# A change to a kernel

A Trainium2 kernel in raw Bass. Each change is traced through the code before it is run; then its result is given, and at the end why.

## The inputs

From the reference program:

~~~python
kernel_name = 'mk_conv_preact_d4_conv_nchw256_r2_c52a7f'
~~~

The reference program's inputs, by name, type and shape:

~~~text
x: float32 [16, 128, 32, 32]
L0_conv_w_off: float32 [3, 128, 3, 3]
L0_conv_b_off: float32 [3]
L0_conv_w_dw: float32 [128, 1, 3, 3]
L0_conv_w_pw: float32 [128, 128, 1, 1]
L1_conv_off_w: float32 [18, 128, 3, 3]
L1_conv_off_b: float32 [18]
L1_conv_mod_w: float32 [9, 128, 3, 3]
L1_conv_mod_b: float32 [9]
L1_conv_w: float32 [128, 128, 3, 3]
L1_conv_b: float32 [128]
L2_conv_weight: float32 [128, 128, 3, 3]
L2_conv_bias: float32 [128]
L2_conv_r_matrix: float32 [128, 128, 3, 3]
L3_conv_proj_in_w: float32 [128, 128]
L3_conv_proj_in_b: float32 [128]
L3_conv_hk_dw_w: float32 [64, 1, 1, 7]
L3_conv_hk_dw_b: float32 [64]
L3_conv_hk_pw_w: float32 [40, 64]
L3_conv_hk_pw_b: float32 [40]
L3_conv_vk_dw_w: float32 [64, 1, 7, 1]
L3_conv_vk_dw_b: float32 [64]
L3_conv_vk_pw_w: float32 [40, 64]
L3_conv_vk_pw_b: float32 [40]
L3_conv_cb_w1: float32 [32, 64]
L3_conv_cb_b1: float32 [32]
L3_conv_cb_w2: float32 [64, 32]
L3_conv_cb_b2: float32 [64]
L3_conv_proj_out_w: float32 [128, 128]
L3_conv_proj_out_b: float32 [128]
~~~

## The kernel

This version passes the check below. Parts that the changes do not touch are left out, as marked.

~~~python
from contextlib import ExitStack
import concourse.bass as bass
from concourse import mybir
F32 = mybir.dt.float32
I32 = mybir.dt.int32
ALU = mybir.AluOpType
ACT = mybir.ActivationFunctionType
AX = mybir.AxisListType
C = 128
H = W = 32
N = H * W
HALF = 512
PAD = 2
PW = W + 2 * PAD
TILES = 8
STRIPS = 4
SW = W // STRIPS
K9 = 9
GROUP = 4
EPS = 1e-5
BR, BC = 10, 12
BLK = BR * BC
C2 = 64
TAPS = 5
LPAD = 3
LW = W + 2 * LPAD
V_B1, V_B2, V_BIN1, V_BIN2, V_BCB1, V_BCB2, V_BOUT, V_DWHB, V_DWVB = range(9)
V_DWH, V_DWV = 9, 16
V_KHB, V_KVB = 23, 28
V_DW0 = 33
V_N = 42
T_IOTA = 0
T_GAVG = T_IOTA + 32
T_ONES = T_GAVG + C
T_BLK = T_ONES + C
T_LIN = T_BLK + C
T_POS = T_LIN + 2 * TILES
T_EY = T_POS + 2 * TILES * K9
T_EX = T_EY + BR
T_SEL = T_EX + K9 * BC
T_ORG = T_SEL + 32
TAB_N = T_ORG + 2 * TILES
NEAR0, NEAR = 2.0, 1.0
EARLY, LATE = 6, 9
DVE_STEPS = 109
START_STEPS = 30
class Signal:
    def __init__(self, sem, per_pass, start=1):
        self.sem, self.per_pass, self.start = sem, per_pass, start
    def at(self, i, n):
        assert self.start or n
        return i * self.per_pass + n + self.start
class Own:
    def __init__(self, eng, steps, i):
        self.eng, self.steps, self.i, self.n = eng, steps, i, 0
    def finished(self, n):
        self.eng.wait_ge(self.steps.sem, self.steps.at(self.i, n))
    def step(self, ins):
        ins.then_inc(self.steps.sem, 1)
        self.n += 1
    def settle(self):
        self.eng.wait_ge(self.steps.sem, self.steps.at(self.i, self.n))
def conv_preact_kernel(nc, x_d, ident_d, tab_d, vec_d, offb_d, w0off_d, w0dw_pw_d, w1off_d, w1_d, w2_d, r2_d,
                       win_d, win2T_d, cb1T_d, cb2T_d, kh_d, kv_d, woT_d, out_d):
    PASSES = x_d.shape[0] // 2
    with ExitStack() as ctx:
        def sb(name, shape, dt=F32):
            return ctx.enter_context(nc.sbuf_tensor(name, shape, dt))
        def sem(name):
            return ctx.enter_context(nc.semaphore(name))
        signals = []
        def signal(name, per_pass):
            signals.append(Signal(sem(name), per_pass))
            return signals[-1]
# ... lines 75 to 83 left out
        w2 = sb("w2", [C, K9, C])
# ... lines 85 to 93 left out
        xin = [sb(f"xin{s}", [C, N]) for s in range(2)]
        x = [sb(f"x{s}", [C, N]) for s in range(2)]
        yout = [sb(f"yout{s}", [C, N]) for s in range(2)]
        xn = [sb(f"xn{s}", [C, PW, PW]) for s in range(2)]
        img = [sb(f"img{s}", [C, PW, PW]) for s in range(2)]
        gst = [sb(f"gst{s}", [C, 24]) for s in range(2)]
        om = [sb(f"om{s}", [C, 3, TILES, K9]) for s in range(2)]
        om0 = [sb(f"om0{s}", [C, 3, TILES]) for s in range(2)]
        mk = [sb(f"mk{s}", [C, TILES * K9]) for s in range(2)]
        xT = [sb(f"xT{s}", [C, TILES, C]) for s in range(2)]
# ... lines 104 to 107 left out
        neg_half = sb("neg_half", [C, 1])
        GTs = sb("GTs", [C, 2, N])
        GT = [GTs[:, b, :] for b in range(2)]
# ... lines 111 to 125 left out
        xc = sb("xc", [C, N])
        xm = q_strips[1]
        at = sb("at", [C, N])
        wss = sb("wss", [C, C])
        wo2 = xT[0][:, 0:2, :]
        st3 = sb("st3", [C, 5])
        ps = [ctx.enter_context(nc.psum_tensor(f"ps{b}", [C, HALF], F32)) for b in range(2)]
        psO = [ctx.enter_context(nc.psum_tensor(f"psO{b}", [C, 2, HALF], F32)) for b in range(2)]
        psT = ctx.enter_context(nc.psum_tensor("psT", [C, 2, HALF], F32))
        iota32 = tab[:, T_IOTA:T_IOTA + 32]
        gavg = tab[:, T_GAVG:T_GAVG + C]
        ones = tab[:, T_ONES:T_ONES + C]
        blk64 = tab[:, T_BLK:T_BLK + C]
# ... lines 139 to 150 left out
        stats_ready = signal("stats_ready", 8)
        group_ready = signal("group_ready", 8)
        var_ready = signal("var_ready", 8)
        rstd_ready = signal("rstd_ready", 8)
        affine_ready = signal("affine_ready", 8)
        xn_ready = signal("xn_ready", 8)
# ... lines 157 to 176 left out
        G_OWN = 1 + K9 * 4
# ... lines 178 to 186 left out
        STEPS = TILES * 3
        POOL_AT = (6, 10, 14, 18)
        N_OWN = 7
# ... lines 190 to 197 left out
        def first_step(layer, s):
            return (2 * TILES + STEPS * s) if layer else TILES * s
        P_X2, P_U, P_XC = 1, 3, 5
        P_MEAN = 7
        P_KERN = 9
        P_GATE = P_KERN + 4 * TAPS
        P_OUT = P_GATE + 2
# ... lines 205 to 207 left out
        l3_wss = signal("l3_wss", 1)
# ... lines 209 to 212 left out
        start_own = signal("start_own", START_STEPS)
        def inner(t):
            return t[:, PAD:PAD + H, PAD:PAD + W]
        def bank(m):
            return psO[(m - 1) // 2 % 2][:, (m - 1) % 2, :]
        def tiled(t, b):
            return t[:, :, 16 * b:16 * b + 16].rearrange("p r (j c) -> p j r c", c=SW)
        def wait_apart(eng, *waits):
            for signal, value in waits:
                eng.wait_ge(signal.sem, value)
            eng.sem_inc(passed[eng], 1)
        block = ctx.enter_context(nc.Block())
        @block.sync
        def _(sp):
            for s in range(2):
                sp.dma_start(xin[s][:], x_d[s, :, :]).then_inc(x_landed[s].sem, 16)
            for dst, src in ((tab, tab_d), (vec, vec_d), (w0off, w0off_d), (offb, offb_d), (pwT, w0dw_pw_d),
                             (ident, ident_d)):
                sp.dma_start(dst[:], src).then_inc(early_landed, 16)
            sp.dma_start(w2[:], w2_d).then_inc(w2_landed, 16)
            sp.dma_start(samp[:, 0:2, :].rearrange("p a b -> p (a b)")[:, 0:K9 * C], r2_d).then_inc(w2_landed, 16)
            for dst, src in ((w1off, w1off_d), (win, win_d), (win2T, win2T_d), (cb1T, cb1T_d), (cb2T, cb2T_d), (w1, w1_d),
                             (kh_w, kh_d), (kv_w, kv_d), (woT, woT_d)):
                sp.dma_start(dst[:], src).then_inc(late_landed, 16)
            def store(i, s):
                sp.wait_ge(y_ready.sem, y_ready.at(i, s + 1))
                sp.dma_start(out_d[2 * i + s, :, :], yout[s][:]).then_inc(y_stored[s].sem, 16)
            if PASSES > 1:
                with sp.Fori(0, PASSES - 1) as i:
                    for s in range(2):
                        sp.wait_ge(added.sem, added.at(i, s + 1))
                        sp.dma_start(xin[s][:], x_d[2 * i + 2 + s, :, :]).then_inc(x_landed[s].sem, 16)
                    for s in range(2):
                        store(i, s)
                    for s in range(2):
                        sp.wait_ge(y_stored[s].sem, y_stored[s].at(i, 16))
                        sp.sem_inc(yout_free.sem, 1)
            for s in range(2):
                store(PASSES - 1, s)
            for s in range(2):
                sp.wait_ge(y_stored[s].sem, y_stored[s].at(PASSES - 1, 16))
        @block.gpsimd
        def _(pool):
            for each in signals:
                pool.sem_inc(each.sem, each.start)
            for t in (xn[0], xn[1], img[0], img[1], x2p, ahp, u3):
                nc.gpsimd.memset(t[:], 0.0).then_inc(borders_zero, 1)
            nc.gpsimd.memset(neg_half[:], -0.5).then_inc(borders_zero, 1)
            pool.wait_ge(borders_zero, 8)
            with pool.Fori(0, PASSES) as i:
                for n in range(8):
                    g = gst[n % 2]
                    pool.wait_ge(var_ready.sem, var_ready.at(i, n + 1))
                    nc.gpsimd.tensor_tensor(out=g[:, 18:19], in0=g[:, 17:18], in1=neg_half[:],
                                            op=ALU.pow).then_inc(rstd_ready.sem, 1)
        @block.tensor
        def _(pe):
            mm = nc.tensor.matmul
            pe.wait_ge(early_landed, EARLY * 16)
            def group_mean(i, n):
                pe.wait_ge(stats_ready.sem, stats_ready.at(i, n + 1))
                mm(ps[n % 2][:, 0:2], gavg, gst[n % 2][:, 12:14], start=True, stop=True).then_inc(group_ready.sem, 1)
            def offset_parts(n, src, w):
                dst = psO[n % 2] if n >= 2 else psT
                for h in range(2):
                    for k in range(K9):
                        g = k % 4
                        last = mm(dst[32 * g:32 * g + 32, h, :], w[:, k, :], window(src)(h, k),
                                  start=(k < 4), stop=(k >= K9 - 4), skip_group_check=True)
                last.then_inc(parts_product.sem, 1)
            def offsets(i, n, m):
                s = n % 2
                pe.wait_ge(parts_ready.sem, parts_ready.at(i, n + 1))
                for t in range(TILES):
                    last = mm(ps[s][:, 4 + m * t:4 + m * t + m], off_parts[s][:, C * t:C * t + C],
                              tab[:, T_SEL:T_SEL + m], start=True, stop=True)
                last.then_inc(offs_ready.sem, 1)
            def image_T(s, finished):
                for q in range(TILES):
                    last = nc.tensor.transpose(psT[:, q // 4, C * (q % 4):C * (q % 4) + C],
                                               q_strips[s][:, C * q:C * q + C], ident[:])
                last.then_inc(finished.sem, 1)
            def conv(dst, wgt, rhs, between={}):
                for h in range(2):
                    for k in range(K9):
                        if (h, k) in between:
                            between[h, k]()
                        last = mm(dst[:, h, :], wgt[:, k, :], rhs(h, k), start=(k == 0), stop=(k == K9 - 1))
                last.then_inc(conv_ready.sem, 1)
            def window(src):
                return lambda h, k: src[:, PAD + 16 * h + k // 3 - 1:PAD + 16 * h + k // 3 + 15,
                                        PAD + k % 3 - 1:PAD + k % 3 - 1 + W]
# ... lines 305 to 373 left out
            def far(i, n):
                pe.wait_ge(far_input.sem, far_input.at(i, n + 1))
                mm(ps[n % 2][:, 2:3], ones, flagf[n % 2][:, 0:1], start=True, stop=True).then_inc(far_count.sem, 1)
            def start_means(j):
                for s in range(2):
                    group_mean(j, s)
            def start_parts(j, s):
                pe.wait_ge(xn_ready.sem, xn_ready.at(j, s + 1))
                if s:
                    pe.wait_ge(parts_ready.sem, parts_ready.at(j, 1))
                offset_parts(s, xn[s], w0off)
            def start_offsets(j):
                for s in range(2):
                    offsets(j, s, 3)
            def start_far(j):
                for s in range(2):
                    far(j, s)
            def one_pass(i, more):
# ... lines 392 to 418 left out
                for s in range(2):
# ... lines 420 to 438 left out
                    def samples(h, k):
                        return samp[:, k, HALF * h:HALF * h + HALF]
# ... lines 441 to 444 left out
                    else:
                        pe.wait_ge(added.sem, added.at(i, 3))
                        conv(psO[0], w1, samples, {(0, 4): lambda: group_mean(i, 4)})
                pe.wait_ge(xn_ready.sem, xn_ready.at(i, 5))
                conv(psO[1], w2, window(xn[0]), {(0, 6): lambda: group_mean(i, 5)})
                pe.wait_ge(xn_ready.sem, xn_ready.at(i, 6))
                conv(psO[0], w2, window(xn[1]), {(0, 6): lambda: group_mean(i, 6)})
                group_mean(i, 7)
                pe.wait_ge(xn_ready.sem, xn_ready.at(i, 8))
                pe.wait_ge(added.sem, added.at(i, 6))
                def img_rows(s, h):
                    return xn[s][:, PAD + 16 * h:PAD + 16 * h + 16, PAD:PAD + W]
                def product(m):
                    if m > 4:
                        pe.wait_ge(l3_act.sem, l3_act.at(i, m - 4))
                    return bank(m)
# ... lines 461 to 465 left out
                for h in range(2):
# ... lines 467 to 469 left out
                    last.then_inc(l3_product.sem, 1)
                def half(m, h, lhsT, rhs):
                    mm(product(m), lhsT, rhs[:, HALF * h:HALF * h + HALF], start=True, stop=True)\
                        .then_inc(l3_product.sem, 1)
                if more:
                    start_means(i + 1)
                for h in range(2):
                    pe.wait_ge(l3_act.sem, l3_act.at(i, P_U + h))
                    half(P_XC + h, h, cb2T[:], u3)
# ... lines 479 to 490 left out
                if more:
                    start_far(i + 1)
                pe.wait_ge(l3_wss.sem, l3_wss.at(i, 1))
                for h in range(2):
                    half(P_GATE + h, h, wss[:], xc)
                pe.wait_ge(l3_maps.sem, l3_maps.at(i, 2))
                pe.wait_ge(l3_act.sem, l3_act.at(i, P_GATE + 1))
                for s in range(2):
                    for h in range(2):
                        hh = slice(HALF * h, HALF * h + HALF)
                        mm(psO[s][:, h, :], woT[:, s, 0, :], sm[:, hh], start=True, stop=False)
                        last = mm(psO[s][:, h, :], wo2[:, s, :], at[:, hh], start=False, stop=True)
                    last.then_inc(l3_product.sem, 1)
            start_means(0)
            start_parts(0, 0)
            start_parts(0, 1)
            start_offsets(0)
            start_far(0)
            pe.wait_ge(late_landed, LATE * 16)
            mm(psT[:, 0, 0:C2], win[:], cb1T[:], start=True, stop=True).then_inc(prep, 1)
            mm(psT[0:C2, 1, 0:1], cb1T[:], vec[0:C2, V_BIN1:V_BIN1 + 1], start=True, stop=True).then_inc(prep, 1)
            pe.wait_ge(weights_ready, 2)
            pe.wait_ge(borders_zero, 8)
# ... lines 514 to 518 left out
        def _(act):
            def copy(out, in_):
                return nc.scalar.activation(out, in_, ACT.Copy)
            def dense(i, base, GTt, Gdr, smp):
                for t in range(TILES):
                    act.wait_ge(GTt.sem, GTt.at(i, base + t + 1))
                    if t >= 2:
                        act.wait_ge(smp.sem, smp.at(i, base + t - 1))
                    else:
                        act.wait_ge(smp.sem, smp.at(i, base))
                    copy(Gd[t % 2][:].rearrange("p q c -> p (q c)"),
                         psT[:].rearrange("p b c -> p (b c)")).then_inc(Gdr.sem, 1)
            def wide_windows(whole):
                return bass.AP(whole.tensor, whole.offset, [whole.ap[0], [SW, STRIPS], [PW, PW], [1, BC]])
            def normalise(i, n):
                s = n % 2
                act.wait_ge(affine_ready.sem, affine_ready.at(i, n + 1))
                src = (xin if n < 2 else x)[s]
                nc.scalar.activation(inner(xn[s]), src[:].rearrange("p (r c) -> p r c", c=W), ACT.Identity,
                                     bias=gst[s][:, 20:21], scale=gst[s][:, 19:20]).then_inc(xn_ready.sem, 1)
            def parts(i, n):
                s = n % 2
                act.wait_ge(parts_product.sem, parts_product.at(i, n + 1))
                for b in range(2):
                    last = copy(off_parts[s].rearrange("p (j b r c) -> p j b r c", b=2, j=STRIPS, c=SW)[:, :, b],
                                (psO[s] if n >= 2 else psT)[:, b, :].rearrange("p (r j c) -> p j r c", j=STRIPS, c=SW))
                last.then_inc(parts_ready.sem, 1)
            def start_normalise(j):
                for s in range(2):
                    normalise(j, s)
            def start_parts(j, s):
                act.wait_ge(xn_ready.sem, xn_ready.at(j, s + 1))
                copy(strip12[s][:], wide_windows(xn[s][:])).then_inc(wide_ready.sem, 1)
                parts(j, s)
            def start_masks(j):
                for s in range(2):
                    act.wait_ge(om_ready.sem, om_ready.at(j, s + 1))
                    nc.scalar.activation(mk[s][:, 0:TILES], om0[s][:, 2, :], ACT.Sigmoid).then_inc(mask_ready.sem, 1)
            def one_pass(i, more):
# ... lines 558 to 628 left out
                        act.sem_inc(g_xT.sem, 1)
                        act.sem_inc(g_Gd.sem, K9 * TILES)
                        act.sem_inc(g_smp_sb.sem, K9)
                for n in range(4, 8):
                    normalise(i, n)
                for h in range(2):
                    act.wait_ge(l3_product.sem, l3_product.at(i, P_X2 + h))
                    nc.scalar.activation(x2p[:, 16 * h:16 * h + 16, LPAD:LPAD + W],
                                         bank(P_X2 + h).rearrange("p (r c) -> p r c", c=W),
                                         ACT.Identity, bias=vec[:, V_BIN2:V_BIN2 + 1]).then_inc(l3_act.sem, 1)
                for h in range(2):
                    act.wait_ge(l3_product.sem, l3_product.at(i, P_U + h))
                    nc.scalar.activation(u3[0:C2, HALF * h:HALF * h + HALF], bank(P_U + h)[0:C2], ACT.Relu,
                                         bias=bu[:]).then_inc(l3_act.sem, 1)
                for h in range(2):
                    act.wait_ge(l3_product.sem, l3_product.at(i, P_XC + h))
                    nc.scalar.activation(xc[:, HALF * h:HALF * h + HALF], bank(P_XC + h), ACT.Identity,
                                         bias=vec[:, V_BCB2:V_BCB2 + 1]).then_inc(l3_act.sem, 1)
                for h in range(2):
                    act.wait_ge(l3_product.sem, l3_product.at(i, P_MEAN + h))
                    copy(xm[:, HALF * h:HALF * h + HALF], bank(P_MEAN + h)).then_inc(l3_act.sem, 1)
                if more:
                    start_normalise(i + 1)
                for v in range(2):
                    for h in range(2):
                        for t in range(TAPS):
# ... lines 655 to 657 left out
                            nc.scalar.activation(kern[:, t, HALF * h:HALF * h + HALF], bank(m), ACT.Tanh,
                                                 bias=vec[:, b:b + 1]).then_inc(l3_act.sem, 1)
                        if more and v == 0:
                            start_parts(i + 1, h)
                if more:
                    start_masks(i + 1)
                for h in range(2):
                    act.wait_ge(l3_product.sem, l3_product.at(i, P_GATE + h))
                    nc.scalar.activation(sg[:, HALF * h:HALF * h + HALF], bank(P_GATE + h), ACT.Sigmoid)\
                        .then_inc(l3_act.sem, 1)
                act.wait_ge(l3_csum.sem, l3_csum.at(i, 1))
                nc.scalar.activation(st3[:, 2:3], st3[:, 1:2], ACT.Sigmoid, scale=1.0 / N).then_inc(l3_csig.sem, 1)
            act.wait_ge(borders_zero, 8)
            start_normalise(0)
            start_parts(0, 0)
            start_parts(0, 1)
            start_masks(0)
# ... lines 675 to 679 left out
        def _(dve):
            v_ = nc.vector
            dve.wait_ge(early_landed, EARLY * 16)
            def weights():
                for k in range(K9):
                    v_.tensor_scalar(w0[:, k, :], pwT[:], vec[:, V_DW0 + k:V_DW0 + k + 1], None, ALU.mult)
                dve.wait_ge(w2_landed, 32)
                n2 = K9 * C
                f2 = w2[:].rearrange("p k o -> p (k o)")
                flat = samp[:].rearrange("p a b -> p (a b)")
                r2, sgn, t2, neg = (flat[:, n * n2:(n + 1) * n2] for n in range(4))
                v_.tensor_scalar(sgn, f2, 0.0, None, ALU.is_gt)
                v_.tensor_scalar(neg, f2, 0.0, None, ALU.is_lt)
                v_.tensor_scalar(t2, r2, 0.5, 0.7, ALU.is_gt, ALU.mult).then_inc(prep_dve, 1)
                dve.wait_ge(prep_dve, 1)
                v_.tensor_tensor(sgn, sgn, neg, ALU.subtract)
                v_.tensor_scalar(r2, r2, 0.5, 0.175, ALU.is_lt, ALU.mult).then_inc(prep_dve, 1)
                dve.wait_ge(prep_dve, 2)
                v_.tensor_tensor(t2, t2, r2, ALU.add).then_inc(prep_dve, 1)
                dve.wait_ge(prep_dve, 3)
                v_.tensor_tensor(t2, t2, sgn, ALU.mult).then_inc(prep_dve, 1)
                dve.wait_ge(prep_dve, 4)
                v_.scalar_tensor_tensor(f2, f2, 0.5, t2, ALU.mult, ALU.add).then_inc(weights_ready, 1)
            def stats(own, n, src):
                g = gst[n % 2]
                for h in range(2):
                    own.step(v_.bn_stats(g[:, 6 * h:6 * h + 6], src[:, HALF * h:HALF * h + HALF]))
                wait_apart(dve, (own.steps, own.steps.at(own.i, own.n)))
                own.step(v_.bn_aggr(g[:, 12:14], g[:, 0:12]))
                own.settle()
                v_.scalar_tensor_tensor(g[:, 13:14], g[:, 12:13], g[:, 12:13], g[:, 13:14], ALU.mult, ALU.add)\
                    .then_inc(stats_ready.sem, 1)
            def affine(own, n):
                g = gst[n % 2]
                dve.wait_ge(group_ready.sem, group_ready.at(own.i, n + 1))
                own.step(v_.tensor_copy(g[:, 14:16], ps[n % 2][:, 0:2]))
                own.settle()
                own.step(v_.scalar_tensor_tensor(g[:, 16:17], g[:, 14:15], g[:, 14:15], g[:, 15:16],
                                                 ALU.mult, ALU.subtract))
                own.settle()
                v_.tensor_scalar(g[:, 17:18], g[:, 16:17], -1.0, EPS, ALU.mult, ALU.add)\
                    .then_inc(var_ready.sem, 1)
                dve.wait_ge(rstd_ready.sem, rstd_ready.at(own.i, n + 1))
                own.step(v_.tensor_scalar(g[:, 19:20], g[:, 18:19], 1.0 / 9 if n // 2 == 1 else 1.0, None, ALU.mult))
                own.settle()
                v_.tensor_scalar(g[:, 20:21], g[:, 14:15], g[:, 19:20], -1.0, ALU.mult, ALU.mult)\
                    .then_inc(affine_ready.sem, 1)
            def hats_dense(s, settle, step, uv, mask, gain):
                h = hat[s]
                step(v_.tensor_tensor(h[:], iota32.unsqueeze(1).broadcast_to((C, 2 * TILES, 32)),
                                      uv.broadcast_to((C, 2 * TILES, 32)), ALU.subtract))
                settle()
                step(v_.scalar_tensor_tensor(h[:], h[:], -1.0, h[:], ALU.mult, ALU.max))
                settle()
                step(v_.tensor_scalar(h[:], h[:], 1.0, 0.0, ALU.subtract, ALU.min))
                settle()
                step(v_.scalar_tensor_tensor(h[:, TILES:], h[:, TILES:], gain, mask.broadcast_to((C, TILES, 32)),
                                             ALU.mult, ALU.mult))
                settle()
            def dense(i_, base, s, GTr, GTt):
                for t in range(TILES):
                    dve.wait_ge(GTt.sem, GTt.at(i_, base + (t - 1 if t >= 2 else 0)))
                    v_.tensor_tensor(GT[t % 2].rearrange("p (j a b) -> p j a b", j=STRIPS, b=SW),
                                     hat[s][:, t, :].unsqueeze(1).unsqueeze(3).broadcast_to((C, STRIPS, H, SW)),
                                     hat[s][:, TILES + t, :].rearrange("p (j b) -> p j b", b=SW).unsqueeze(2)
                                     .broadcast_to((C, STRIPS, H, SW)), ALU.mult).then_inc(GTr.sem, 1)
            def far_flag(own, s, offsets, reach):
                own.step(v_.tensor_reduce(out=flagf[s][:, 1:2], in_=offsets,
                                          op=ALU.max, axis=AX.X, apply_absolute_value=True))
                own.settle()
                v_.tensor_scalar(flagf[s][:, 0:1], flagf[s][:, 1:2], reach, None, ALU.is_gt)\
                    .then_inc(far_input.sem, 1)
            def load_flag(i, n):
                dve.wait_ge(far_count.sem, far_count.at(i, n + 1))
                v_.tensor_copy(flag[n % 2][:], ps[n % 2][:, 2:3]).then_inc(far_ready.sem, 1)
            def block_copy(i, o, b):
                dve.wait_ge(n_blkp.sem, n_blkp.at(i, o + 1))
                if o >= 2:
                    dve.wait_ge(n_smp.sem, n_smp.at(i, o - 1))
                v_.tensor_copy(xblk[b][:].rearrange("p h c -> p (h c)"), psT[0:BLK, 1, 0:2 * C])\
                    .then_inc(n_blk.sem, 1)
            def tile_order(s, src):
                return v_.tensor_copy(q_strips[s][:].rearrange("p (j r c) -> p j r c", j=STRIPS, c=SW),
                                      inner(src).rearrange("p r (j c) -> p j r c", c=SW))
            def start_stats(own):
                for s in range(2):
                    dve.wait_ge(x_landed[s].sem, x_landed[s].at(own.i, 16))
                    stats(own, s, xin[s])
            def start_affine(own):
                for s in range(2):
                    affine(own, s)
            def start_offsets(own):
                for s in range(2):
                    dve.wait_ge(offs_ready.sem, offs_ready.at(own.i, s + 1))
                    v_.tensor_tensor(om0[s][:].rearrange("p g t -> p t g"),
                                     ps[s][:, 4:4 + 3 * TILES].rearrange("p (t g) -> p t g", g=3),
                                     offb[:, 27:30].unsqueeze(1).broadcast_to((C, TILES, 3)), ALU.add)\
                        .then_inc(om_ready.sem, 1)
                    dve.wait_ge(om_ready.sem, om_ready.at(own.i, s + 1))
                    far_flag(own, s, om0[s][:, 0:2, :].rearrange("p g t -> p (g t)"), NEAR0)
# ... lines 780 to 792 left out
            def one_pass(i, more):
                own = Own(dve, dve_own, i)
                nxt = Own(dve, start_own, i + 1)
                def pool3(s, part):
                    if part == 0:
                        dve.wait_ge(xn_ready.sem, xn_ready.at(i, 3 + s))
                    else:
                        own.settle()
# ... lines 801 to 810 left out
                for s in range(2):
                    wait_apart(dve, (far_ready, far_ready.at(i, s + 1)))
                    far = dve.value_load(flag[s][0:1, 0:1])
                    with dve.If(far > 0):
                        dve.wait_ge(xn_ready.sem, xn_ready.at(i, s + 1))
                        tile_order(s, xn[s]).then_inc(strips_ready.sem, 1)
                        dense(i, TILES * s, s, GT_ready, GTt_ready)
# ... lines 818 to 846 left out
                for s in range(2):
# ... lines 848 to 861 left out
                        def gstep(ins):
                            ins.then_inc(g_own.sem, 1)
                            count[0] += 1
                        def gsettle():
                            v = g_own.at(i, G_OWN * s + count[0])
                            dve.wait_ge(g_own.sem, v if tap[0] is None else v + tap[0] * 4)
# ... lines 868 to 887 left out
                    with dve.Else():
                        cnt = [0]
                        def nstep(ins):
                            ins.then_inc(n_own.sem, 1)
                            cnt[0] += 1
                        def nsettle():
                            dve.wait_ge(n_own.sem, n_own.at(i, N_OWN * s + cnt[0]))
                        TK = TILES * K9
# ... lines 896 to 917 left out
                        for n in range(STEPS + 1):
                            if n < STEPS:
# ... lines 920 to 924 left out
                                v_.tensor_tensor(GT1[n % 2][:].rearrange("p k (a b) -> p k a b", b=BC),
                                                 hy[:, t, three, :].unsqueeze(3).broadcast_to((C, 3, BR, BC)),
                                                 hx[:, t, three, :].unsqueeze(2).broadcast_to((C, 3, BR, BC)),
                                                 ALU.mult).then_inc(n_GT.sem, 1)
                            if n:
                                block_copy(i, first_step(1, s) + n - 1, (n - 1) % 2)
# ... lines 931 to 940 left out
                    dve.wait_ge(added.sem, added.at(i, 3 + s))
                    stats(own, 4 + s, x[s])
                    affine(own, 4 + s)
                for s in range(2):
                    dve.wait_ge(conv_ready.sem, conv_ready.at(i, 5 + s))
                    v_.scalar_tensor_tensor(x[s][:], psO[1 - s][:].rearrange("p b c -> p (b c)"),
                                            vec[:, V_B2:V_B2 + 1], x[s][:], ALU.add, ALU.add).then_inc(added.sem, 1)
                    dve.wait_ge(added.sem, added.at(i, 5 + s))
                    stats(own, 6 + s, x[s])
                    affine(own, 6 + s)
                if more:
                    start_stats(nxt)
                def rows3(t, h):
                    return t[:, HALF * h:HALF * h + HALF].rearrange("p (r c) -> p r c", c=W)
                for v in range(2):
# ... lines 956 to 958 left out
                    def shifted(t, d, h, v=v):
                        return t[:, 16 * h:16 * h + 16, d:d + W] if v == 0 else t[:, 16 * h + d:16 * h + d + 16, :]
                    done = [own.n, own.n]
                    for h, d in [(h, n - 3 * h) for n in range(10) for h in range(2) if 0 <= n - 3 * h < 7]:
# ... lines 963 to 976 left out
                            done[h] = own.n
                        else:
                            ins.then_inc(l3_dw.sem, 1)
                        if more and (v, h, d) == (0, 0, 6):
                            start_affine(nxt)
                    if more and v == 1:
                        start_offsets(nxt)
                    for h in range(2):
# ... lines 985 to 999 left out
                        def term(t):
                            if t in (0, 4):
                                own.finished(pair_done)
                            dve.wait_ge(l3_act.sem, l3_act.at(i, P_KERN + TAPS * (2 * v + h) + t))
                            own.step(v_.scalar_tensor_tensor(terms[t], taps[t], 0.5 if t in (0, 4) else 1.0,
                                                             rows3(kern[:, t, :], h), ALU.mult, ALU.mult))
                            done[t] = own.n
                        def add(t):
                            own.finished(max(done["sum"] if t > 1 else done[0], done[t]))
                            if t == 4 and v == 1:
                                own.step(v_.scalar_tensor_tensor(out, out, 1.0, terms[t], ALU.mult, ALU.add,
                                                                 accum_out=st3[:, 3 * h:3 * h + 1]))
                            else:
                                own.step(v_.tensor_tensor(out, out, terms[t], ALU.add))
                            done["sum"] = own.n
# ... lines 1015 to 1018 left out
                        own.settle()
                own.step(v_.tensor_tensor(st3[:, 4:5], st3[:, 0:1], st3[:, 3:4], ALU.add))
                own.settle()
                v_.tensor_scalar(wss[:], blk64, st3[:, 4:5], 1.0 / N, ALU.mult, ALU.mult).then_inc(l3_wss.sem, 1)
                dve.wait_ge(l3_act.sem, l3_act.at(i, P_MEAN + 1))
                v_.scalar_tensor_tensor(tmp3, at[:], 1.0, xm[:], ALU.mult, ALU.mult, accum_out=st3[:, 1:2])\
                    .then_inc(l3_csum.sem, 1)
                if more:
                    start_hats(nxt, 0)
                dve.wait_ge(l3_act.sem, l3_act.at(i, P_GATE + 1))
                v_.tensor_tensor(sm, sg, xc[:], ALU.mult).then_inc(l3_maps.sem, 1)
                dve.wait_ge(l3_csig.sem, l3_csig.at(i, 1))
                v_.tensor_scalar(wo2, woT[:, :, 1, :], st3[:, 2:3], None, ALU.mult).then_inc(l3_maps.sem, 1)
                if more:
                    start_hats(nxt, 1)
# ... lines 1034 to 1038 left out
                        .then_inc(y_ready.sem, 1)
                assert own.n == DVE_STEPS and nxt.n == (START_STEPS if more else 0), (own.n, nxt.n)
            first = Own(dve, start_own, 0)
            start_stats(first)
            start_affine(first)
            weights()
            start_offsets(first)
            for s in range(2):
# ... lines 1047 to 1061 left out
    row, col = p // SW, p % SW
# ... lines 1063 to 1084 left out
    both = lambda v: np.concatenate([v, v])
    taps = lambda w: np.ascontiguousarray(w.transpose(1, 2, 3, 0).reshape(w.shape[1], K9, w.shape[0]))
    def diagonal(w):
        z = np.zeros((2, w.shape[0], 2, w.shape[1]), np.float32)
        z[0, :, 0] = w
        z[1, :, 1] = w
        return z.reshape(2 * w.shape[0], 2 * w.shape[1])
    def output_weights(w):
        z = np.zeros((2, C2, 2, 2, C), np.float32)
        for s in range(2):
            for m in range(2):
                z[s, :, s, m] = w[C2 * m:C2 * m + C2]
        return z.reshape(C, 2, 2, C)
    def strip(w, b):
        heads = np.arange(C2) // (C2 // 8)
        ws = np.stack([diagonal(w[heads * TAPS + t].T) for t in range(TAPS)], 1)
        return np.ascontiguousarray(ws), np.stack([both(b[heads * TAPS + t]) for t in range(TAPS)], 1)
# ... lines 1102 to 1135 left out
        "w2": taps(a["L2_conv_weight"]),
# ... lines 1137 to 1145 left out
def kernel(**inputs):
    import numpy as np
    import concourse.bacc as bacc
    from concourse.bass_utils import run_bass_kernel_spmd
    arrays = {k: np.ascontiguousarray(v) for k, v in layout({k: np.asarray(v) for k, v in inputs.items()}).items()}
    nc = bacc.Bacc("TRN2", target_bir_lowering=False, num_devices=1)
    args = [nc.dram_tensor(f"in_{k}", v.shape, mybir.dt.from_np(v.dtype), kind="ExternalInput").ap()
            for k, v in arrays.items()]
    out = nc.dram_tensor("out", arrays["x"].shape, F32, kind="ExternalOutput").ap()
    conv_preact_kernel(nc, *args, out)
    r = run_bass_kernel_spmd(nc, [{f"in_{k}": v for k, v in arrays.items()}], core_ids=[0])
    return r.results[0]["out"].reshape(inputs["x"].shape)
~~~

## The check

Each version is built for the chip and then run in the instruction-level simulator with its race detector on. The run must end, and the outputs must be finite and agree with the reference within bounds. A version can fail by a data race, a semaphore race, a deadlock, NaN or inf, wrong values, a read of memory that it has not written, or a refusal by the build. The simulator fills memory that was never written with NaN and refuses most reads of bytes that still belong to an earlier tile. The race detector takes semaphore waits and drains, with what follows from them, as order. Queue order serves between TensorE's matmuls and transposes, except in the row-tile case below; on another engine it does not order a compute instruction's write after an earlier compute instruction's read, whatever the distance. It also counts as data races, when nothing orders them, two engines on one PSUM bank and 32-partition quadrant, reads included; two matmuls from different row tiles of one tiling mode into one bank and quadrant; and two Pool instructions in which different Q7 cores both read or both write the same 16 partitions, the cores being counted from each operand's start partition. A wait on an engine's compute instruction covers its earlier compute instructions. Most reads of SBUF or PSUM bytes last written under another tensor's name are refused, padding included.

## Change 1, to the kernel above

~~~diff
--- before.py
+++ after.py
@@ -96,7 +96,8 @@
         yout = [sb(f"yout{s}", [C, N]) for s in range(2)]
         xn = [sb(f"xn{s}", [C, PW, PW]) for s in range(2)]
         img = [sb(f"img{s}", [C, PW, PW]) for s in range(2)]
-        gst = [sb(f"gst{s}", [C, 24]) for s in range(2)]
+        gst = [sb(f"gst{s}", [C, 21]) for s in range(2)]
+        gst0 = [sb(f"gst0{s}", [C, 21]) for s in range(2)]
         om = [sb(f"om{s}", [C, 3, TILES, K9]) for s in range(2)]
         om0 = [sb(f"om0{s}", [C, 3, TILES]) for s in range(2)]
         mk = [sb(f"mk{s}", [C, TILES * K9]) for s in range(2)]
@@ -126,7 +127,7 @@
         xc = sb("xc", [C, N])
         xm = q_strips[1]
         at = sb("at", [C, N])
-        wss = sb("wss", [C, C])
+        wss = xT[0][:, 2, :]
         wo2 = xT[0][:, 0:2, :]
         st3 = sb("st3", [C, 5])
         ps = [ctx.enter_context(nc.psum_tensor(f"ps{b}", [C, HALF], F32)) for b in range(2)]
@@ -213,6 +214,12 @@
         start_own = signal("start_own", START_STEPS)
         def inner(t):
             return t[:, PAD:PAD + H, PAD:PAD + W]
+        def norm(n):
+            return (gst0 if n < 2 else gst)[n % 2]
+        def block0_norm(s, first):
+            return s if first else s - 2
+        def block3_norm(s, more):
+            return (8 if more else 6) + s
         def bank(m):
             return psO[(m - 1) // 2 % 2][:, (m - 1) % 2, :]
         def tiled(t, b):
@@ -259,24 +266,38 @@
                 nc.gpsimd.memset(t[:], 0.0).then_inc(borders_zero, 1)
             nc.gpsimd.memset(neg_half[:], -0.5).then_inc(borders_zero, 1)
             pool.wait_ge(borders_zero, 8)
-            with pool.Fori(0, PASSES) as i:
-                for n in range(8):
-                    g = gst[n % 2]
-                    pool.wait_ge(var_ready.sem, var_ready.at(i, n + 1))
-                    nc.gpsimd.tensor_tensor(out=g[:, 18:19], in0=g[:, 17:18], in1=neg_half[:],
-                                            op=ALU.pow).then_inc(rstd_ready.sem, 1)
+            def rsqrt(i, n):
+                g = norm(n)
+                pool.wait_ge(var_ready.sem, var_ready.at(i, n + 1))
+                nc.gpsimd.tensor_tensor(out=g[:, 18:19], in0=g[:, 17:18], in1=neg_half[:],
+                                        op=ALU.pow).then_inc(rstd_ready.sem, 1)
+            def one_pass(i, more):
+                for n in range(2, 6):
+                    rsqrt(i, n)
+                if more:
+                    for s in range(2):
+                        rsqrt(i + 1, block0_norm(s, False))
+                for s in range(2):
+                    rsqrt(i, block3_norm(s, more))
+            for s in range(2):
+                rsqrt(0, block0_norm(s, True))
+            if PASSES > 1:
+                with pool.Fori(0, PASSES - 1) as i:
+                    one_pass(i, True)
+            one_pass(PASSES - 1, False)
         @block.tensor
         def _(pe):
             mm = nc.tensor.matmul
             pe.wait_ge(early_landed, EARLY * 16)
             def group_mean(i, n):
                 pe.wait_ge(stats_ready.sem, stats_ready.at(i, n + 1))
-                mm(ps[n % 2][:, 0:2], gavg, gst[n % 2][:, 12:14], start=True, stop=True).then_inc(group_ready.sem, 1)
+                g = norm(n)
+                mm(ps[n % 2][:, 0:2], gavg, g[:, 12:14], start=True, stop=True).then_inc(group_ready.sem, 1)
             def offset_parts(n, src, w):
                 dst = psO[n % 2] if n >= 2 else psT
                 for h in range(2):
                     for k in range(K9):
-                        g = k % 4
+                        g = (K9 * h + k) % 4
                         last = mm(dst[32 * g:32 * g + 32, h, :], w[:, k, :], window(src)(h, k),
                                   start=(k < 4), stop=(k >= K9 - 4), skip_group_check=True)
                 last.then_inc(parts_product.sem, 1)
@@ -374,9 +395,9 @@
             def far(i, n):
                 pe.wait_ge(far_input.sem, far_input.at(i, n + 1))
                 mm(ps[n % 2][:, 2:3], ones, flagf[n % 2][:, 0:1], start=True, stop=True).then_inc(far_count.sem, 1)
-            def start_means(j):
-                for s in range(2):
-                    group_mean(j, s)
+            def start_means(j, first):
+                for s in range(2):
+                    group_mean(j, block0_norm(s, first))
             def start_parts(j, s):
                 pe.wait_ge(xn_ready.sem, xn_ready.at(j, s + 1))
                 if s:
@@ -446,10 +467,11 @@
                         pe.wait_ge(added.sem, added.at(i, 3))
                         conv(psO[0], w1, samples, {(0, 4): lambda: group_mean(i, 4)})
                 pe.wait_ge(xn_ready.sem, xn_ready.at(i, 5))
-                conv(psO[1], w2, window(xn[0]), {(0, 6): lambda: group_mean(i, 5)})
+                conv(psO[1], w2, window(xn[0]), {(0, 6): lambda: group_mean(i, 5),
+                                                 **({(1, 1): lambda: start_means(i + 1, False)} if more else {})})
                 pe.wait_ge(xn_ready.sem, xn_ready.at(i, 6))
-                conv(psO[0], w2, window(xn[1]), {(0, 6): lambda: group_mean(i, 6)})
-                group_mean(i, 7)
+                conv(psO[0], w2, window(xn[1]), {(0, 6): lambda: group_mean(i, block3_norm(0, more))})
+                group_mean(i, block3_norm(1, more))
                 pe.wait_ge(xn_ready.sem, xn_ready.at(i, 8))
                 pe.wait_ge(added.sem, added.at(i, 6))
                 def img_rows(s, h):
@@ -471,8 +493,6 @@
                 def half(m, h, lhsT, rhs):
                     mm(product(m), lhsT, rhs[:, HALF * h:HALF * h + HALF], start=True, stop=True)\
                         .then_inc(l3_product.sem, 1)
-                if more:
-                    start_means(i + 1)
                 for h in range(2):
                     pe.wait_ge(l3_act.sem, l3_act.at(i, P_U + h))
                     half(P_XC + h, h, cb2T[:], u3)
@@ -492,7 +512,7 @@
                     start_far(i + 1)
                 pe.wait_ge(l3_wss.sem, l3_wss.at(i, 1))
                 for h in range(2):
-                    half(P_GATE + h, h, wss[:], xc)
+                    half(P_GATE + h, h, wss, xc)
                 pe.wait_ge(l3_maps.sem, l3_maps.at(i, 2))
                 pe.wait_ge(l3_act.sem, l3_act.at(i, P_GATE + 1))
                 for s in range(2):
@@ -501,7 +521,7 @@
                         mm(psO[s][:, h, :], woT[:, s, 0, :], sm[:, hh], start=True, stop=False)
                         last = mm(psO[s][:, h, :], wo2[:, s, :], at[:, hh], start=False, stop=True)
                     last.then_inc(l3_product.sem, 1)
-            start_means(0)
+            start_means(0, True)
             start_parts(0, 0)
             start_parts(0, 1)
             start_offsets(0)
@@ -532,10 +552,11 @@
                 return bass.AP(whole.tensor, whole.offset, [whole.ap[0], [SW, STRIPS], [PW, PW], [1, BC]])
             def normalise(i, n):
                 s = n % 2
+                g = norm(n)
                 act.wait_ge(affine_ready.sem, affine_ready.at(i, n + 1))
                 src = (xin if n < 2 else x)[s]
                 nc.scalar.activation(inner(xn[s]), src[:].rearrange("p (r c) -> p r c", c=W), ACT.Identity,
-                                     bias=gst[s][:, 20:21], scale=gst[s][:, 19:20]).then_inc(xn_ready.sem, 1)
+                                     bias=g[:, 20:21], scale=g[:, 19:20]).then_inc(xn_ready.sem, 1)
             def parts(i, n):
                 s = n % 2
                 act.wait_ge(parts_product.sem, parts_product.at(i, n + 1))
@@ -543,9 +564,9 @@
                     last = copy(off_parts[s].rearrange("p (j b r c) -> p j b r c", b=2, j=STRIPS, c=SW)[:, :, b],
                                 (psO[s] if n >= 2 else psT)[:, b, :].rearrange("p (r j c) -> p j r c", j=STRIPS, c=SW))
                 last.then_inc(parts_ready.sem, 1)
-            def start_normalise(j):
-                for s in range(2):
-                    normalise(j, s)
+            def start_normalise(j, first):
+                for s in range(2):
+                    normalise(j, block0_norm(s, first))
             def start_parts(j, s):
                 act.wait_ge(xn_ready.sem, xn_ready.at(j, s + 1))
                 copy(strip12[s][:], wide_windows(xn[s][:])).then_inc(wide_ready.sem, 1)
@@ -629,7 +650,7 @@
                         act.sem_inc(g_xT.sem, 1)
                         act.sem_inc(g_Gd.sem, K9 * TILES)
                         act.sem_inc(g_smp_sb.sem, K9)
-                for n in range(4, 8):
+                for n in (4, 5, block3_norm(0, more), block3_norm(1, more)):
                     normalise(i, n)
                 for h in range(2):
                     act.wait_ge(l3_product.sem, l3_product.at(i, P_X2 + h))
@@ -648,7 +669,7 @@
                     act.wait_ge(l3_product.sem, l3_product.at(i, P_MEAN + h))
                     copy(xm[:, HALF * h:HALF * h + HALF], bank(P_MEAN + h)).then_inc(l3_act.sem, 1)
                 if more:
-                    start_normalise(i + 1)
+                    start_normalise(i + 1, False)
                 for v in range(2):
                     for h in range(2):
                         for t in range(TAPS):
@@ -668,7 +689,7 @@
                 act.wait_ge(l3_csum.sem, l3_csum.at(i, 1))
                 nc.scalar.activation(st3[:, 2:3], st3[:, 1:2], ACT.Sigmoid, scale=1.0 / N).then_inc(l3_csig.sem, 1)
             act.wait_ge(borders_zero, 8)
-            start_normalise(0)
+            start_normalise(0, True)
             start_parts(0, 0)
             start_parts(0, 1)
             start_masks(0)
@@ -701,7 +722,7 @@
                 dve.wait_ge(prep_dve, 4)
                 v_.scalar_tensor_tensor(f2, f2, 0.5, t2, ALU.mult, ALU.add).then_inc(weights_ready, 1)
             def stats(own, n, src):
-                g = gst[n % 2]
+                g = norm(n)
                 for h in range(2):
                     own.step(v_.bn_stats(g[:, 6 * h:6 * h + 6], src[:, HALF * h:HALF * h + HALF]))
                 wait_apart(dve, (own.steps, own.steps.at(own.i, own.n)))
@@ -710,7 +731,7 @@
                 v_.scalar_tensor_tensor(g[:, 13:14], g[:, 12:13], g[:, 12:13], g[:, 13:14], ALU.mult, ALU.add)\
                     .then_inc(stats_ready.sem, 1)
             def affine(own, n):
-                g = gst[n % 2]
+                g = norm(n)
                 dve.wait_ge(group_ready.sem, group_ready.at(own.i, n + 1))
                 own.step(v_.tensor_copy(g[:, 14:16], ps[n % 2][:, 0:2]))
                 own.settle()
@@ -761,13 +782,13 @@
             def tile_order(s, src):
                 return v_.tensor_copy(q_strips[s][:].rearrange("p (j r c) -> p j r c", j=STRIPS, c=SW),
                                       inner(src).rearrange("p r (j c) -> p j r c", c=SW))
-            def start_stats(own):
+            def start_stats(own, first):
                 for s in range(2):
                     dve.wait_ge(x_landed[s].sem, x_landed[s].at(own.i, 16))
-                    stats(own, s, xin[s])
-            def start_affine(own):
-                for s in range(2):
-                    affine(own, s)
+                    stats(own, block0_norm(s, first), xin[s])
+            def start_affine(own, first):
+                for s in range(2):
+                    affine(own, block0_norm(s, first))
             def start_offsets(own):
                 for s in range(2):
                     dve.wait_ge(offs_ready.sem, offs_ready.at(own.i, s + 1))
@@ -941,15 +962,16 @@
                     dve.wait_ge(added.sem, added.at(i, 3 + s))
                     stats(own, 4 + s, x[s])
                     affine(own, 4 + s)
+                if more:
+                    start_stats(nxt, False)
+                    start_affine(nxt, False)
                 for s in range(2):
                     dve.wait_ge(conv_ready.sem, conv_ready.at(i, 5 + s))
                     v_.scalar_tensor_tensor(x[s][:], psO[1 - s][:].rearrange("p b c -> p (b c)"),
                                             vec[:, V_B2:V_B2 + 1], x[s][:], ALU.add, ALU.add).then_inc(added.sem, 1)
                     dve.wait_ge(added.sem, added.at(i, 5 + s))
-                    stats(own, 6 + s, x[s])
-                    affine(own, 6 + s)
-                if more:
-                    start_stats(nxt)
+                    stats(own, block3_norm(s, more), x[s])
+                    affine(own, block3_norm(s, more))
                 def rows3(t, h):
                     return t[:, HALF * h:HALF * h + HALF].rearrange("p (r c) -> p r c", c=W)
                 for v in range(2):
@@ -977,8 +999,6 @@
                             done[h] = own.n
                         else:
                             ins.then_inc(l3_dw.sem, 1)
-                        if more and (v, h, d) == (0, 0, 6):
-                            start_affine(nxt)
                     if more and v == 1:
                         start_offsets(nxt)
                     for h in range(2):
@@ -1019,7 +1039,7 @@
                         own.settle()
                 own.step(v_.tensor_tensor(st3[:, 4:5], st3[:, 0:1], st3[:, 3:4], ALU.add))
                 own.settle()
-                v_.tensor_scalar(wss[:], blk64, st3[:, 4:5], 1.0 / N, ALU.mult, ALU.mult).then_inc(l3_wss.sem, 1)
+                v_.tensor_scalar(wss, blk64, st3[:, 4:5], 1.0 / N, ALU.mult, ALU.mult).then_inc(l3_wss.sem, 1)
                 dve.wait_ge(l3_act.sem, l3_act.at(i, P_MEAN + 1))
                 v_.scalar_tensor_tensor(tmp3, at[:], 1.0, xm[:], ALU.mult, ALU.mult, accum_out=st3[:, 1:2])\
                     .then_inc(l3_csum.sem, 1)
@@ -1039,8 +1059,8 @@
                         .then_inc(y_ready.sem, 1)
                 assert own.n == DVE_STEPS and nxt.n == (START_STEPS if more else 0), (own.n, nxt.n)
             first = Own(dve, start_own, 0)
-            start_stats(first)
-            start_affine(first)
+            start_stats(first, True)
+            start_affine(first, True)
             weights()
             start_offsets(first)
             for s in range(2):
~~~

### Trace

1. Hunks in diff order.
 - `gst` shrinks from 24 to 21 columns, and `gst0` is added (two tensors of 21 columns).
 - `wss` becomes `xT[0][:, 2, :]`.
 - `norm`, `block0_norm` and `block3_norm` choose the buffer and the running number.
 - Pool: the 8-count loop becomes `rsqrt` in the order 0,1 | 2..5, next block 0, block 3.
 - PE: `group_mean` uses `norm(n)`; `offset_parts` takes `g = (K9 * h + k) % 4`; `start_means(i + 1)` moves into the conv on `psO[1]` at (1,1); block 3 means are renumbered; the gate product uses the new `wss`.
 - ACT: `normalise` uses `norm`, with new numbers.
 - DVE: `stats` and `affine` use `norm`; `start_stats` and `start_affine` move to just before the block 3 loop; the `wss` write goes to the new place.

2. Numbers. `at(i, n) = 8i + n + 1` for these signals. With more passes to come, next block 0 is n = -2, -1 of pass i+1. `stats_ready.at(i+1, -1)` = 8i+8 and `at(i+1, 0)` = 8i+9, which are the seventh and eighth increments of pass i. Block 3 is n = 8, 9: `at(i, 9)` = 8i+10 and `at(i, 10)` = 8i+11. The next pass goes on at n = 2: `at(i+1, 3)` = 8i+12. For i = 0 this gives 2, 3 for the first block, 4..7 for n = 2..5, 8, 9 for next block 0, 10, 11 for block 3, then 12. The last pass uses 6, 7 for block 3 and ends at 8·PASSES+1. There is no gap or overlap. The assertion in `at` holds because start is 1.

3. Do all engines keep one order? DVE runs 4, 5, -2, -1, 8, 9. PE runs mean 4 in the w1 conv, 5 at (0,6), -2 and -1 at (1,1), 8 at (0,6) of the next conv, then 9. Pool runs 2..5, -2, -1, 8, 9. These agree. ACT differs: it normalises 4, 5, 8, 9 and only later -2, -1. Its wait for -2 is `affine_ready` ≥ 8i+8, already met by then. `xn_ready` is counted by ACT's own order, so block 3 remains its seventh and eighth increments and `xn_ready.at(i, 8)` still means block 3. `start_parts` waits `xn_ready.at(j, s + 1)`, which is next block 0. The counts match.

4. Buffers and gain. `norm(-2)` is `gst0[0]`, `norm(-1)` is `gst0[1]`, `norm(8)` is `gst[0]`. The gain test `n // 2 == 1` gives -1 for -2 and -1, and 4 for 8 and 9, so 1/9 remains for 2 and 3 only. The largest column used is 20:21, inside 21. Columns 0..13 come from `stats`, 14..17 and 19..20 from `affine`, 18 from Pool, each before its reader. The names "gst00" and "gst01" do not clash with "gst0" and "gst1". Space falls: 512 bytes of `wss` go, 2·84 come and 2·12 go.

5. Why must `gst0` be separate? Next block 0's scale and bias wait for `start_normalise` while block 3 goes through `gst`. `gst0` is rewritten only at the next pass's `start_stats`. By then DVE has consumed results that follow ACT's `xn_ready` for block 1, which cover the earlier block 0 reads of columns 19 and 20. For `gst`, `affine(8)` rewrites what ACT reads in normalise 4; DVE has waited `conv_ready.at(i, 5)`, and PE started that conv after `xn_ready.at(i, 5)`. Image 1 has the same chain with 6. The WAR cases are ordered.

6. Can the moved means deadlock? PE enters the `psO[1]` conv after normalise 4, supplies mean 5 at (0,6), then needs stats -2 and -1 at (1,1). DVE after affine 5 runs `start_stats`, needing only `x_landed`. SP issues those loads after `added.at(i, s + 1)`, long past. Both stats precede `start_affine`, which PE then serves. DVE next waits `conv_ready` 5, which PE reaches with nothing further from DVE. In the `psO[0]` conv, mean 8 needs stats 8, after `conv_ready` 5; mean 9 needs `conv_ready` 6, which that conv raises first. No cycle.

7. Banks `ps[0]` and `ps[1]`. Mean -2 writes `ps[0]` after stats -2, behind affine 4's copy, which was settled. Mean -1 writes `ps[1]` after affine 5's settled copy. Mean 8 follows affine -2's copy and mean 9 follows affine -1's. While DVE reads `ps[0]` for -2, PE may write `ps[1]`, a different bank. Later `offsets` on these banks waits `parts_ready`, which follows normalise and so every copy. No collision. The interposed matmul goes to another bank, so its `start=True` clears no bit of the open `psO[1]` group; the Trainium skill's PSUM page limits the clear to the output's own bank and quadrants.

8. `offset_parts`. h = 0 is unchanged. For h = 1, k = 0..3 give g = 1, 2, 3, 0, so each quadrant's first product has start. k = 5..8 give g = 2, 3, 0, 1, so each last one has stop. Taps are spread over different quadrants, but every quadrant's parts are summed together: the old assignment already put nine taps over four. All products span 128 rows, so these are column tiles. Banks h = 0 and 1 are separate. The result changes only in rounding.

9. `wss` in `xT[0]`. Row 2 does not meet `wo2` at rows 0:2. The DVE write precedes the gate reads by `l3_wss`. This pass's PE reads of `xT[0]` precede the block 1 conv, which DVE has consumed. The next pass's writers of `xT[0]` must already follow the `wo2` reads, issued by PE after the gate products; matmuls complete in program order per the TensorE page of the Trainium skill. The tensor name is the same for writer and reader. Other aliases in the lines left out cannot be judged.

10. Does ACT now overwrite `xn` too early? `start_normalise` is no longer held by the late affine. It still sits behind the wait for product `P_MEAN + 1`, covering PE's earlier img reads. The KERN products cannot all precede it: product 13 needs `l3_act` 9, after it, so that point never protected them. DVE's depthwise inputs are `x2p` and `ahp`. `xin` was loaded before `start_stats`. Closed on the printed lines.

11. Did the removed `start_affine` supply waits that the depthwise loop needed? Its settles covered earlier DVE work, but the last pass runs that loop without it and passes. Step counts stay: `nxt` performs the same stats, affine, offsets and hats steps in the same order, and `own` loses none.

12. Lines left out of `one_pass`, `near`, `dense` and `start_hats` do not decide any of the above, except possible aliases of `xT[0]` row 2. The riskiest new access is that `wss` write, ordered by `l3_wss` and by the later `wo2` reads. No fault was found, so the forecast is a pass.

Verdict before the run: it passes the check (chance of passing: 84 in 100).

### Result

The version passed the check.

## Why change 1 passed

A near version failed with a data race:

~~~text
PsumBankConflict: PSUM bank conflict (core 0): PE WRITE(ps0) and the earlier DVE READ(ps0) both use PSUM bank 0, partitions 0-31, and nothing orders them: the earlier instruction is DVE instruction #273 and engine PE is only synchronized with DVE instructions through #272.
Prior Instruction I-7531 : DVE TensorCopy wait:S[group_ready]>=R[DVE_tmp_7528] out=[dt.float32@gst00_set+14:[[21, 128], [1, 2]]] in=[dt.float32@ps0_set+510:[[512, 128], [1, 2]]]  update:S[start_own]++1
[cut]
~~~

From that version to this one (the hunks that bear on the fault; 4 others are left out):

~~~diff
--- before.py
+++ after.py
@@ -216,5 +216,5 @@
             return t[:, PAD:PAD + H, PAD:PAD + W]
         def norm(n):
-            return (gst0[n % 2], HALF - 2) if n < 2 else (gst[n % 2], 0)
+            return (gst0 if n < 2 else gst)[n % 2]
         def block0_norm(s, first):
             return s if first else s - 2
@@ -292,6 +292,6 @@
             def group_mean(i, n):
                 pe.wait_ge(stats_ready.sem, stats_ready.at(i, n + 1))
-                g, col = norm(n)
-                mm(ps[n % 2][:, col:col + 2], gavg, g[:, 12:14], start=True, stop=True).then_inc(group_ready.sem, 1)
+                g = norm(n)
+                mm(ps[n % 2][:, 0:2], gavg, g[:, 12:14], start=True, stop=True).then_inc(group_ready.sem, 1)
             def offset_parts(n, src, w):
                 dst = psO[n % 2] if n >= 2 else psT
@@ -732,7 +732,7 @@
                     .then_inc(stats_ready.sem, 1)
             def affine(own, n):
-                g, col = norm(n)
+                g = norm(n)
                 dve.wait_ge(group_ready.sem, group_ready.at(own.i, n + 1))
-                own.step(v_.tensor_copy(g[:, 14:16], ps[n % 2][:, col:col + 2]))
+                own.step(v_.tensor_copy(g[:, 14:16], ps[n % 2][:, 0:2]))
                 own.settle()
                 own.step(v_.scalar_tensor_tensor(g[:, 16:17], g[:, 14:15], g[:, 14:15], g[:, 15:16],
@@ -965,4 +965,5 @@
                 if more:
                     start_stats(nxt, False)
+                    start_affine(nxt, False)
                 for s in range(2):
                     dve.wait_ge(conv_ready.sem, conv_ready.at(i, 5 + s))
@@ -971,6 +972,4 @@
                     dve.wait_ge(added.sem, added.at(i, 5 + s))
                     stats(own, block3_norm(s, more), x[s])
-                    if more and s == 0:
-                        start_affine(nxt, False)
                     affine(own, block3_norm(s, more))
                 def rows3(t, h):
~~~

The tightest place is bank `ps0`. Two of the block means that share it come one after the other: next block 0's (n = -2), copied by DVE in `affine`, and block 3's (n = 8), written by PE at `(0, 6)` of the second `w2` conv. PE's mean waits only on `stats_ready`. It is safe because `start_affine(nxt, False)` stands directly after `start_stats(nxt, False)`, before the loop with `stats(own, block3_norm(s, more), x[s])`. The signal for n = 8 therefore comes from a DVE instruction after the settled copy of -2, and the wait covers it; n = 9 and `ps1` follow likewise.

The near version ran `start_affine` after `stats` of n = 8. That signal then preceded the copy. The message shows it: DVE #273, the TensorCopy from `ps0_set+510` to `gst00_set+14`, is unordered with a PE write, and PE is synchronized only through #272. The message does not name the PE matmul; in the code mean 8 is PE's next write into `ps0` after mean -2, and its `stats_ready` signal is raised by the DVE compute instruction just before that copy. Separate columns, `HALF - 2` against 0, did not help. The rule, from the message and the Trainium skill's PSUM page, is that engines collide per bank and 32-partition quadrant, not per address.

On a chip. No chip run of this version is shown, and a pass in the simulator leaves that open.

The trace in hindsight. The forecast was right. Step 7 decided it: "Mean 8 follows affine -2's copy", resting on the DVE order set out in step 6, though it did not quote the `stats_ready` wait that carries the order. The counts recount correctly: 8i+8 and 8i+9 for next block 0, 8i+10 and 8i+11 for block 3, and quadrants 1, 2, 3, 0 for h = 1.

Step 12 ranked the `wss` write as riskiest, while the near run points to the `ps` banks. Step 9 on the writers of `xT[0]`, and step 10 on "x2p and ahp" as depthwise inputs, rested partly on left-out lines; the pass settles both for the simulator only, and only as far as this run executed those lines.

To carry over. When a mean or its evacuation is moved among others that share a PSUM bank, check that the signal releasing the next PE write into that bank is raised after the previous DVE copy out of it. Disjoint columns do not replace that order.
